# Set-up of the first-layer weights split into two halves, with the second half moved behind the first hidden product and the PSUM banks of the set-up steps reassigned

A Trainium2 kernel in raw Bass, reviewed for correctness before it was run.

## The reference

~~~python
import numpy as np
import jax
import jax.numpy as jnp
def _softmax(x, axis=-1):
    return jax.nn.softmax(x, axis=axis)
def _gelu(x):
    return jax.nn.gelu(x, approximate=True)
def _silu(x):
    return jax.nn.silu(x)
def _sigmoid(x):
    return jax.nn.sigmoid(x)
def _layernorm(x, axis=-1, eps=1e-05):
    m = jnp.mean(x, axis=axis, keepdims=True)
    v = jnp.var(x, axis=axis, keepdims=True)
    return (x - m) / jnp.sqrt(v + eps)
def _scatter_add(tgt, idx, src, axis=0):
    return tgt.at[idx].add(src)
def _segment_sum(src, seg, n):
    return jax.ops.segment_sum(src, seg, n)
kernel_name = 'mk_prb_d1_jaxref_r4_89203e'
def setup_inputs(seed: int=0):
    np.random.seed(seed)
    _w = jnp.asarray
    def _L0_attn_setup():
        import jax, jax.numpy as jnp
        import numpy as np
        B, T, D, P, ALPHA, PR = (4, 1024, 256, 128, 4, 64)
        key = jax.random.key(seed)
        ks = jax.random.split(key, 9)
        g = lambda k, shape, scale: jax.random.normal(k, shape, jnp.float32) * scale
        return {'x': jax.random.normal(ks[0], (B, T, D), jnp.float32), 'W_toP': g(ks[1], (D, P), D ** (-0.5)), 'W_U': g(ks[2], (D, P, ALPHA), D ** (-0.5)), 'W_F': g(ks[3], (D, P), D ** (-0.5)), 'W_V': g(ks[4], (P, ALPHA), 1.0), 'W_lam': g(ks[5], (P, PR), P ** (-0.5)), 'B_mat': g(ks[6], (P, PR), P ** (-0.5)), 'C_mat': g(ks[7], (PR, P), PR ** (-0.5)), 'W_fromP': g(ks[8], (P, D), P ** (-0.5))}
    _L0_attn_in = _L0_attn_setup()
    def _L0_ffn_setup():
        import jax, jax.numpy as jnp
        import numpy as np
        def _bitlinear(x, w_latent):
            scale = jax.lax.stop_gradient(jnp.clip(jnp.mean(jnp.abs(w_latent), axis=1, keepdims=True), 1e-05, None))
            tern = jnp.clip(jnp.round(w_latent / scale), -1.0, 1.0)
            w = w_latent + jax.lax.stop_gradient(tern - w_latent)
            return x @ (w * scale).T
        key = jax.random.key(seed)
        ks = jax.random.split(key, 6)
        dim, hidden, rank = (256, 1024, 16)
        B, S = (4, 1024)
        x = jax.random.normal(ks[0], (B, S, dim), dtype=jnp.float32)
        w_fc = 0.02 * jax.random.normal(ks[1], (hidden, dim), dtype=jnp.float32)
        w_proj = 0.02 * jax.random.normal(ks[2], (dim, hidden), dtype=jnp.float32)
        u = 0.02 * jax.random.normal(ks[3], (hidden, rank), dtype=jnp.float32)
        v = 0.02 * jax.random.normal(ks[4], (rank, dim), dtype=jnp.float32)
        fast_b = jax.random.normal(ks[5], (rank, rank), dtype=jnp.float32)
        gate = jnp.float32(0.05)
        return {'x': x, 'fast_b': fast_b, 'w_fc': w_fc, 'w_proj': w_proj, 'u': u, 'v': v, 'gate': gate}
    _L0_ffn_in = _L0_ffn_setup()
    _d = {'L0_attn_x': _L0_attn_in['x'], 'L0_attn_W_toP': _L0_attn_in['W_toP'], 'L0_attn_W_U': _L0_attn_in['W_U'], 'L0_attn_W_F': _L0_attn_in['W_F'], 'L0_attn_W_V': _L0_attn_in['W_V'], 'L0_attn_W_lam': _L0_attn_in['W_lam'], 'L0_attn_B_mat': _L0_attn_in['B_mat'], 'L0_attn_C_mat': _L0_attn_in['C_mat'], 'L0_attn_W_fromP': _L0_attn_in['W_fromP'], 'L0_ffn_fast_b': _L0_ffn_in['fast_b'], 'L0_ffn_w_fc': _L0_ffn_in['w_fc'], 'L0_ffn_w_proj': _L0_ffn_in['w_proj'], 'L0_ffn_u': _L0_ffn_in['u'], 'L0_ffn_v': _L0_ffn_in['v'], 'L0_ffn_gate': _L0_ffn_in['gate']}
    _x0 = _d['L0_attn_x']
    _d['L0_attn_x'] = jax.random.normal(jax.random.fold_in(jax.random.key(seed), 1), (16, 1024, 256), dtype=_x0.dtype)
    del _x0
    return _d
def reference(L0_attn_x, L0_attn_W_toP, L0_attn_W_U, L0_attn_W_F, L0_attn_W_V, L0_attn_W_lam, L0_attn_B_mat, L0_attn_C_mat, L0_attn_W_fromP, L0_ffn_fast_b, L0_ffn_w_fc, L0_ffn_w_proj, L0_ffn_u, L0_ffn_v, L0_ffn_gate):
    def _L0_attn_ref(x, W_toP, W_U, W_F, W_V, W_lam, B_mat, C_mat, W_fromP):
        import jax, jax.numpy as jnp
        import numpy as np
        B, T, D, P, ALPHA, PR = (4, 1024, 256, 128, 4, 64)
        pre = jnp.einsum('btd,dp->btp', x, W_toP)
        U = jnp.einsum('btd,dpa->btpa', x, W_U)
        Fg = jax.nn.sigmoid(jnp.einsum('btd,dp->btp', x, W_F))
        Y = U * W_V
        t = Y.sum(-1) + pre
        lam = jax.nn.sigmoid(jnp.einsum('btp,pr->btr', Fg, W_lam))
        u_in = jnp.einsum('btp,pr->btr', t, B_mat)
        def step(s, inp):
            l, u = inp
            s = l * s + u
            return (s, s)
        s0 = jnp.zeros((x.shape[0], PR), x.dtype)
        _, s_seq = jax.lax.scan(step, s0, (lam.transpose(1, 0, 2), u_in.transpose(1, 0, 2)))
        s_seq = s_seq.transpose(1, 0, 2)
        t_tilde = t + jnp.einsum('btr,rp->btp', s_seq, C_mat)
        h = jnp.einsum('btp,pd->btd', t_tilde, W_fromP)
        return h
    def _L0_ffn_ref(x, fast_b, w_fc, w_proj, u, v, gate):
        import jax, jax.numpy as jnp
        import numpy as np
        def _bitlinear(x, w_latent):
            scale = jax.lax.stop_gradient(jnp.clip(jnp.mean(jnp.abs(w_latent), axis=1, keepdims=True), 1e-05, None))
            tern = jnp.clip(jnp.round(w_latent / scale), -1.0, 1.0)
            w = w_latent + jax.lax.stop_gradient(tern - w_latent)
            return x @ (w * scale).T
        h = _bitlinear(x, w_fc) + gate * (x @ v.T @ fast_b.T @ u.T)
        r = jnp.maximum(h, 0.0)
        return _bitlinear(r * r, w_proj)
    x = L0_attn_x
    xn = _layernorm(x, axis=-1)
    x = x + _L0_attn_ref(xn, L0_attn_W_toP, L0_attn_W_U, L0_attn_W_F, L0_attn_W_V, L0_attn_W_lam, L0_attn_B_mat, L0_attn_C_mat, L0_attn_W_fromP) + _L0_ffn_ref(xn, L0_ffn_fast_b, L0_ffn_w_fc, L0_ffn_w_proj, L0_ffn_u, L0_ffn_v, L0_ffn_gate)
    return x
_drawn_inputs = setup_inputs
def setup_inputs(seed=0):
    import zlib
    import numpy as np
    out = dict(_drawn_inputs(seed))
    spreads = {}
    factors = {'L0_ffn_fast_b': 8.0,
     'L0_ffn_w_fc': 6.575,
     'L0_ffn_w_proj': 5.217,
     'L0_ffn_u': 8.0,
     'L0_ffn_v': 8.0,
     'L0_attn_W_F': 8.0,
     'L0_attn_W_lam': 3.539}
    for name, (base, spread) in spreads.items():
        noise = np.random.default_rng([zlib.crc32(name.encode()), seed]).standard_normal(out[name].shape)
        drawn = base * np.exp(spread * noise) if base else spread * noise
        out[name] = jnp.asarray(drawn.astype(out[name].dtype))
    for name, factor in factors.items():
        out[name] = (out[name] * factor).astype(out[name].dtype)
    return out
~~~

## The kernel before

This version passed the check below.

Parts that the change does not touch are left out, as marked.

~~~python
from contextlib import ExitStack
import concourse.bass as bass
from concourse import mybir
F32 = mybir.dt.float32
F32R = mybir.dt.float32r
I32 = mybir.dt.int32
ALU = mybir.AluOpType
ACT = mybir.ActivationFunctionType
AX = mybir.AxisListType
P = 128
TOK = 512
CH = TOK // P
UNROLL = 4
LAG = 2
QR = 4
EPS = 1e-5
NEWTON = 3
POOL_STEPS = 4 + 4 * NEWTON - 1
RSQRT_BITS = float(0x5F3759DF)
def at(tile, per, more):
    value = tile * per + more
    return max(value, 0) if isinstance(value, int) else value
def ring_dma(tile, slot, ring):
    return at(tile, 16 // ring, 16 - slot * 16 // ring)
def build(nc, x, W_toP, W_U, W_F, W_V, W_lam, B_mat, C_mat, W_fromP, fast_b, w_fc, w_proj, u, v, gate, out):
    NB, T, D = x.shape
    HID = w_fc.shape[0]
    PR = W_lam.shape[1]
    R = fast_b.shape[0]
    AL = W_V.shape[1]
    NT = NB * T // TOK
    TPS = T // TOK
    KD = D // P
    H = HID // P
# ... lines 35 to 37 left out
    with ExitStack() as ctx:
        def sb(name, shape, dt=F32):
            return ctx.enter_context(nc.sbuf_tensor(name, shape, dt))
        def sem(name):
            return ctx.enter_context(nc.semaphore(name))
        wfc_nat = sb("wfc_nat", [P, H, D])
        wpj_nat = sb("wpj_nat", [P, KD, HID])
        wtop_nat = sb("wtop_nat", [P, KD, P])
# ... lines 46 to 55 left out
        gate_all = sb("gate_all", [P, 1])
        ident = sb("ident", [P, P])
        sigmoid_ahead = sb("sigmoid_ahead", [P, CH])
        tern1 = sb("tern1", [P, KD, HID], F32R)
        tern2 = sb("tern2", [P, H, D], F32R)
        low_st = sb("low_st", [P, HID], F32R)
        wt_h = sb("wt_h", [P, KD, P], F32R)
        wt_l = sb("wt_l", [P, KD, P], F32R)
# ... lines 64 to 73 left out
        s2 = sb("s2", [P, KD])
        s1_half = sb("s1_half", [P, H])
        s1_neg = sb("s1_neg", [P, H])
        s2_half = sb("s2_half", [P, KD])
# ... lines 78 to 80 left out
        gate_s1 = sb("gate_s1", [P, H])
        sign1 = sb("sign1", [P, H, D])
        sign2 = sb("sign2", [P, KD, HID])
        wt_nat = sb("wt_nat", [P, KD, P])
        wtT = sb("wtT", [P, D])
# ... lines 86 to 89 left out
        low_hr = sb("low_hr", [P, H, R], F32R)
        low_rep = sb("low_rep", [P, H, P])
        xbuf = sb("xbuf", [P, UNROLL, CH, D])
        stats = sb("stats", [P, CH, 6])
# ... lines 94 to 101 left out
        xn = sb("xn", [P, CH, D])
        xT_h = sb("xT_h", [P, 2, KD, TOK], F32R)
        xT_l = sb("xT_l", [P, 2, KD, TOK], F32R)
        fg = sb("fg", [P, TOK])
        fg_h = sb("fg_h", [P, TOK], F32R)
        fg_l = sb("fg_l", [P, TOK], F32R)
        decay_lo = sb("decay_lo", [PR, TOK])
        decay_in = sb("decay_in", [PR, TOK])
        lam = sb("lam", [PR, TOK])
        s_seq = sb("s_seq", [PR, 2, TOK])
        s_st = sb("s_st", [P, TOK], F32R)
        z_st = sb("z_st", [P, 2, TOK], F32R)
        t_h = sb("t_h", [P, TOK], F32R)
        t_l = sb("t_l", [P, TOK], F32R)
        r_buf = sb("r_buf", [P, 2, TOK])
        q_buf = sb("q_buf", [P, QR, TOK])
        q_h = sb("q_h", [P, QR, TOK], F32R)
        q_l = sb("q_l", [P, QR, TOK], F32R)
        yT = sb("yT", [P, KD, TOK])
        obuf = sb("obuf", [P, 2, CH, D])
        abs_out = q_buf[:, 0:KD, :].rearrange("p a b -> p (a b)")
        bank = [ctx.enter_context(nc.psum_tensor(f"bank{n}", [P, TOK], F32)) for n in range(8)]
        p_bank = bank[0:2]
        y_bank = bank[2:4]
        m_bank = bank[4:8]
        w_loaded = {n: sem(f"w_loaded_{n}") for n in ("u", "fc", "v", "b", "low", "gate", "mat", "proj", "from")}
        x_loaded = [sem(f"x_loaded{n}") for n in range(UNROLL)]
# ... lines 129 to 139 left out
        low_h_done = sem("low_h_done")
        prep_pe = sem("prep_pe")
        prep_act = sem("prep_act")
        prep_vec = sem("prep_vec")
        prep_dve = sem("prep_dve")
        below1_done = sem("below1_done")
        below2_done = sem("below2_done")
        sign1_ready = sem("sign1_ready")
        sign2_ready = sem("sign2_ready")
        wt_ready = sem("wt_ready")
        low_ready = sem("low_ready")
        wt_split = sem("wt_split")
        uz_split = sem("uz_split")
        bn_done = sem("bn_done")
        var_done = sem("var_done")
        guess_done = sem("guess_done")
        pool_steps = sem("pool_steps")
        rstd_done = sem("rstd_done")
        xn_done = sem("xn_done")
        xT_ready = sem("xT_ready")
        xTh_done = sem("xTh_done")
        xTl_done = sem("xTl_done")
        f_ready = sem("f_ready")
        fgh_done = sem("fgh_done")
        fgl_done = sem("fgl_done")
        uz_ready = sem("uz_ready")
        zh_done = sem("zh_done")
        zl_done = sem("zl_done")
        decay_ready = sem("decay_ready")
        decay_lo_done = sem("decay_lo_done")
        decay_in_done = sem("decay_in_done")
        lam_done = sem("lam_done")
        scan_done = sem("scan_done")
        sh_done = sem("sh_done")
        sl_done = sem("sl_done")
        t_ready = sem("t_ready")
        th_done = sem("th_done")
        tl_done = sem("tl_done")
        p_ready = sem("p_ready")
        r_done = sem("r_done")
        q_done = sem("q_done")
        qh_done = sem("qh_done")
        ql_done = sem("ql_done")
        q_used = sem("q_used")
        y0_done = sem("y0_done")
        y1_done = sem("y1_done")
        oT_ready = sem("oT_ready")
        added = sem("added")
        prep_banks = [bank[n] for n in (0, 1, 2, 3, 7, 0, 0, 1, 2, 3, 7, 1, 2, 3, 2, 3, 2, 3)]
        readers = ["act",
                   "vec",
                   "act", "act",
                   "vec",
                   "vec",
                   "act", "act", "act", "act",
                   "act", "act",
                   "act",
                   "act", "act", "act", "act",
                   "vec"]
        V_STEP, WT_STEP, U_STEP, WTB_STEP, LOW_STEP, T1_STEP, LST_STEP, WFT_STEP, T2_STEP, WF_STEP = (
            0, 1, 2, 4, 5, 6, 10, 12, 13, 17)
        def prep_bank(step):
            return prep_banks[step]
        def wait_read(eng, step):
            who = readers[step]
            eng.wait_ge(prep_act if who == "act" else prep_vec, readers[:step + 1].count(who))
        block = ctx.enter_context(nc.Block())
        def run_tiles(eng, tile_steps):
            for i in range(UNROLL):
                tile_steps(i, i)
            with eng.Fori(1, NT // UNROLL - 1) as turn:
                for k in range(UNROLL):
                    tile_steps(turn * UNROLL + k, k)
            for k in range(UNROLL):
                tile_steps(NT - UNROLL + k, k)
        def is_tile(i, n):
            return isinstance(i, int) and i == n
        @block.sync
        def _(sp):
            def load(dst, src, name):
                sp.dma_start(dst, src).then_inc(w_loaded[name], 16)
            sp.dma_start(xbuf[:, 0, :, :], x_t[0]).then_inc(x_loaded[0], 16)
            load(wu_nat[:, :, :], W_U.rearrange("(k p) n a -> p k (n a)", p=P), "u")
            load(wfc_nat[:, :, :], w_fc.rearrange("(h p) d -> p h d", p=P), "fc")
            load(fb_nat[:, :], fast_b, "low")
            load(wf_nat[:, :, :], W_F.rearrange("(k p) n -> p k n", p=P), "mat")
            load(cc_nat[0:PR, :], C_mat, "mat")
            load(cc_nat[PR:P, :], C_mat, "mat")
            load(wpj_nat[:, :, :], w_proj.rearrange("(g p) h -> p g h", p=P), "proj")
            load(wfrom_nat[:, :], W_fromP, "from")
            for n in range(1, UNROLL):
                sp.dma_start(xbuf[:, n, :, :], x_t[n]).then_inc(x_loaded[n], 16)
            def tile_steps(i, k):
                if is_tile(i, 0):
                    return
                sp.wait_ge(added, at(i, 2, 0))
                sp.dma_start(out_t[bass.ds(i - 1, 1)].rearrange("n p c d -> p (n c) d"),
                             obuf[:, (k - 1) % 2, :, :]).then_inc(stored[(k - 1) % 2], 16)
                if isinstance(i, int) and i + 3 >= NT:
                    return
# ... lines 240 to 243 left out
            for j in range(2):
                sp.wait_ge(added, 2 * NT - 1 + j)
                cs = slice(2 * j, 2 * j + 2)
                sp.dma_start(out_t[NT - 1][:, cs, :], obuf[:, (NT - 1) % 2, cs, :]
                             ).then_inc(stored[(NT - 1) % 2], 16)
# ... lines 249 to 251 left out
        def _(pool):
            pool.memset(ident[:, :], 0.0).then_inc(ident_ready, 1)
            pool.wait_ge(ident_ready, 1)
            pool.affine_select(out=ident[:, :], in_=ident[:, :], compare_op=ALU.not_equal, fill=1.0,
                               base=0, pattern=[[-1, P]], channel_multiplier=1).then_inc(ident_ready, 1)
            for tile, value in ((c_half, 0.5), (c_quarter, 0.25), (c_minus_half, -0.5), (c_three_half, 1.5),
                                (c_count, 1.0 / D), (c_eps, EPS)):
                ins = pool.memset(tile[:, :], value)
            ins.then_inc(ident_ready, 1)
            pool.memset(low_rep[:, :, 0:PR], 0.0).then_inc(zeros_ready, 1)
            pool.memset(z_st[0:PR, :, :].bitcast(F32), 0.0).then_inc(zeros_ready, 1)
            def moments_of(i):
# ... lines 264 to 282 left out
                for n in range(NEWTON):
# ... lines 284 to 287 left out
                    if n < NEWTON - 1:
                        link(ins)
                    else:
                        ins.then_inc(rstd_done, 1)
                assert steps[0] == POOL_STEPS
# ... lines 293 to 312 left out
        def _(act):
            def load(dst, src, name):
                act.dma_start(dst, src).then_inc(w_loaded[name], 16)
            load(wv_all[:, :], W_V.rearrange("n a -> (n a)").rearrange("(o m) -> o m", o=1)
                 .broadcast_to([P, P * AL]), "u")
# ... lines 318 to 323 left out
            def t_high(i):
                act.wait_ge(t_ready, at(i, 1, 1))
                act.wait_ge(q_used, at(i, H, 1 - H))
                act.activation(t_h[:, :], m_bank[3][:, :], ACT.Copy).then_inc(th_done, 1)
            def xT_high(i, k):
                for half in range(KD):
                    act.wait_ge(xT_ready, at(i, KD, half + 1))
                    act.wait_ge(p_ready, at(i, H, -H))
                    act.activation(xT_h[:, k % 2, half, :], m_bank[half][:, :], ACT.Copy).then_inc(xTh_done, 1)
            def gates(i):
                act.wait_ge(f_ready, at(i, 1, 1))
# ... lines 335 to 338 left out
            def z_high(i, k):
                act.wait_ge(uz_ready, at(i, 1, 1))
                act.wait_ge(p_ready, at(i, H, -H))
                act.activation(z_st[PR:P, k % 2, :], m_bank[0][PR:P, :], ACT.Copy).then_inc(zh_done, 1)
            def decay_low(i):
                act.wait_ge(decay_ready, at(i, 1, 1))
                act.wait_ge(decay_in_done, at(i, 1, 0))
                act.activation(decay_lo[:, :], m_bank[2][PR:P, :], ACT.Copy).then_inc(decay_lo_done, 1)
            def decay(i):
                act.wait_ge(decay_in_done, at(i, 1, 1))
# ... lines 349 to 357 left out
                act.wait_ge(ql_done, at(i, H, h + 1 - QR))
                act.activation(q_buf[:, h % QR, :], r_buf[:, h % 2, :], ACT.Square).then_inc(q_done, 1)
            def y_scaled(i):
                act.wait_ge(q_used, at(i, H, H))
                act.wait_ge(oT_ready, at(i, 2, 0))
                act.activation(yT[:, 0, :], y_bank[0][:, :], ACT.Copy, scale=s2[:, 0:1]).then_inc(y0_done, 1)
            act.wait_ge(ident_ready, 3)
            act.activation(sigmoid_ahead[:, :], c_half[:, :], ACT.Sigmoid)
            act.wait_ge(w_loaded["fc"], 16)
            for h in range(H):
                if h:
                    act.wait_ge(abs1_done, h)
                act.activation(abs_out[:, 0:D], wfc_nat[:, h, :], ACT.Abs, accum_out=s1[:, h:h + 1]).then_inc(abs1_done, 1)
            act.wait_ge(w_loaded["mat"], 16 * 4)
            for hi, of in ((wf_h[:, :, :], wf_nat[:, :, :]), (wlam_hl[:, 0:PR], wlam_nat[:, :]),
                           (cc_h[:, :], cc_nat[:, :])):
                act.activation(hi, of, ACT.Copy).then_inc(split_hi, 1)
            def written(step):
                act.wait_ge(prep_pe, step + 1)
                return prep_bank(step)
            b = written(V_STEP)
            act.activation(uz_nat[:, :, PR:P], b[:, 0:KD * 4 * R].rearrange("p (k n) -> p k n", k=KD),
                           ACT.Copy).then_inc(prep_act, 1)
            xT_high(0, 0)
            for n in range(2):
                b = written(U_STEP + n)
                act.activation(uT[:, n * TOK:(n + 1) * TOK], b[0:R, :], ACT.Copy).then_inc(prep_act, 1)
            wait_read(act, WTB_STEP)
            wait_read(act, V_STEP)
            act.activation(uz_h[:, :, :], uz_nat[:, :, :], ACT.Copy).then_inc(uz_h_done, 1)
            act.wait_ge(w_loaded["proj"], 16)
            act.wait_ge(abs1_done, H)
            for g in range(KD):
                if g:
                    act.wait_ge(abs2_done, g)
                act.activation(abs_out, wpj_nat[:, g, :], ACT.Abs, accum_out=s2[:, g:g + 1]).then_inc(abs2_done, 1)
            gates(0)
            wait_read(act, LOW_STEP)
            act.activation(low_hr[:, :, :], low_nat[:, :, :], ACT.Copy).then_inc(low_h_done, 1)
            z_high(0, 0)
            for n in range(4):
                b = written(T1_STEP + n)
                act.activation(tern1[:, n // 2, (n % 2) * TOK:(n % 2 + 1) * TOK], b[:, :], ACT.Copy).then_inc(prep_act, 1)
            for n in range(2):
                b = written(LST_STEP + n)
                act.activation(low_st[:, n * TOK:(n + 1) * TOK], b[:, :], ACT.Copy).then_inc(prep_act, 1)
            decay_low(0)
            decay(0)
            def second_layer_out():
                b = written(WFT_STEP)
                act.wait_ge(s2_ready, 1)
                for g in range(KD):
                    ins = act.activation(wfromT[:, g, :], b[:, g * P:(g + 1) * P], ACT.Copy, scale=s2_inv[:, g:g + 1])
                ins.then_inc(prep_act, 1)
                for n in range(4):
                    b = written(T2_STEP + n)
                    act.activation(tern2[:, 2 * n:2 * n + 2, :], b[:, :].rearrange("p (h o) -> p h o", h=2),
                                   ACT.Copy).then_inc(prep_act, 1)
                b = written(WF_STEP)
                act.activation(wfrom_h[:, :], b[:, 0:D], ACT.Copy).then_inc(wfrom_h_done, 1)
            def tile_steps(i, k):
                last = is_tile(i, NT - 1)
                for h in range(H):
                    if h == 0 and not is_tile(i, 0):
                        t_high(i)
                    if h == 2 and not is_tile(i, 0):
                        y_scaled(i - 1)
                    relu(i, h)
                    if h == 5 and not last:
                        decay(i + 1)
                    square(i, h)
                    if is_tile(i, 0) and h == 0:
                        second_layer_out()
                        t_high(0)
                    if last:
                        continue
                    if h == 0:
                        xT_high(i + 1, k + 1)
                    if h == 2:
                        gates(i + 1)
                    if h == 3:
                        z_high(i + 1, k + 1)
                    if h == 4:
                        decay_low(i + 1)
            run_tiles(act, tile_steps)
            y_scaled(NT - 1)
        @block.vector
        def _(dve):
            links = [0]
# ... lines 447 to 470 left out
            def z_low(i, k):
                dve.wait_ge(zh_done, at(i, 1, 1))
                rows = slice(PR + 2 * R, P)
                dve.tensor_tensor(z_st[rows, k % 2, :], m_bank[0][rows, :], z_st[rows, k % 2, :],
                                  ALU.subtract).then_inc(zl_done, 1)
# ... lines 476 to 483 left out
            def scan(i, k):
# ... lines 485 to 487 left out
                if k % TPS:
                    before = s_seq[:, (k - 1) % 2, TOK - 1:TOK]
                dve.tensor_tensor_scan(s_seq[:, k % 2, :], lam[:, :], m_bank[0][0:PR, :], before,
                                       ALU.mult, ALU.add).then_inc(scan_done, 1)
# ... lines 492 to 504 left out
            def add_residual(i, k):
                dve.wait_ge(stored[k % 2], at(i, 8, 16 - 8 * (k % 2) - 16))
                for j in range(2):
                    dve.wait_ge(oT_ready, at(i, 2, j + 1))
                    cs = slice(2 * j, 2 * j + 2)
                    dve.tensor_tensor(obuf[:, k % 2, cs, :],
                                      m_bank[1 + 2 * j][:, :].rearrange("p (c d) -> p c d", c=2),
# ... lines 512 to 517 left out
            dve.wait_ge(w_loaded["u"], 16 * 3)
            for kd in range(KD):
                ins = dve.tensor_tensor(wu_nat[:, kd, :], wu_nat[:, kd, :], wv_all[:, :], ALU.mult)
            link(ins)
            guess(0)
# ... lines 523 to 527 left out
            dve.tensor_tensor(wt_l[:, :, :], wt_nat[:, :, :], wt_h[:, :, :], ALU.subtract).then_inc(wt_split, 1)
            def scales(s, half, neg, inv, count, summed, ready):
                dve.wait_ge(*summed)
                link(dve.tensor_scalar(s[:, :], s[:, :], 1.0 / count, 1e-5, ALU.mult, ALU.max))
                dve.tensor_scalar(half[:, :], s[:, :], 0.5, None, ALU.mult)
                dve.reciprocal(inv[:, :], s[:, :])
                dve.tensor_scalar(neg[:, :], s[:, :], -0.5, None, ALU.mult).then_inc(ready, 1)
                dve.wait_ge(ready, 1)
            def written(step):
                dve.wait_ge(prep_pe, step + 1)
                return prep_bank(step)
            def below(sign, w, neg, rows, below_done):
                for n in rows:
                    dve.tensor_scalar(sign[:, n, :], w[:, n, :], neg[:, n:n + 1], None, ALU.is_lt
                                      ).then_inc(below_done, 1)
            def signs(sign, w, half, rows, below_done, ready):
                for n in rows:
                    dve.wait_ge(below_done, n + 1)
                    dve.scalar_tensor_tensor(sign[:, n, :], w[:, n, :], half[:, n:n + 1], sign[:, n, :],
                                             ALU.is_gt, ALU.subtract).then_inc(ready, 1)
            b = written(WT_STEP)
            dve.tensor_copy(wtT[:, :], b[:, 0:D]).then_inc(prep_vec, 1)
            norm(0, 0, range(CH))
            scales(s1, s1_half, s1_neg, s1_inv, D, (abs1_done, H), s1_ready)
            dve.wait_ge(w_loaded["gate"], 16)
            link(dve.tensor_scalar(gate_s1[:, :], s1_inv[:, :], gate_all[:, 0:1], None, ALU.mult))
            below(sign1, wfc_nat, s1_neg, range(H // 2), below1_done)
            xT_low(0, 0)
            b = written(WTB_STEP)
            dve.tensor_copy(uz_nat[:, :, 0:PR], b[:, 0:KD * PR].rearrange("p (k n) -> p k n", k=KD)
                            ).then_inc(prep_vec, 1)
            below(sign1, wfc_nat, s1_neg, range(H // 2, H), below1_done)
            dve.wait_ge(uz_h_done, 1)
            dve.tensor_tensor(uz_l[:, :, :], uz_nat[:, :, :], uz_h[:, :, :], ALU.subtract).then_inc(uz_split, 1)
            signs(sign1, wfc_nat, s1_half, range(H // 2), below1_done, sign1_ready)
            b = written(LOW_STEP)
            dve.tensor_tensor(low_nat[:, :, :], b[:, 0:H * R].rearrange("p (h r) -> p h r", h=H),
                              gate_s1[:, :].rearrange("p (h o) -> p h o", o=1).broadcast_to([P, H, R]),
                              ALU.mult).then_inc(prep_vec, 1)
            signs(sign1, wfc_nat, s1_half, range(H // 2, H), below1_done, sign1_ready)
            dve.wait_ge(low_h_done, 1)
            dve.wait_ge(zeros_ready, 1)
            for n in range(4):
                cols = slice(PR + n * R, PR + (n + 1) * R)
                if n % 2 == 0:
                    ins = dve.tensor_copy(low_rep[:, :, cols], low_hr[:, :, :])
                else:
                    ins = dve.tensor_tensor(low_rep[:, :, cols], low_nat[:, :, :], low_hr[:, :, :], ALU.subtract)
            ins.then_inc(low_ready, 1)
            z_low(0, 0)
            moments(1, 1)
            scales(s2, s2_half, s2_neg, s2_inv, HID, (abs2_done, KD), s2_ready)
            below(sign2, wpj_nat, s2_neg, range(KD), below2_done)
            decay_sum(0)
            guess(1)
            signs(sign2, wpj_nat, s2_half, range(KD), below2_done, sign2_ready)
            scan(0, 0)
            def tile_steps(i, k):
                last = is_tile(i, NT - 1)
                two_more = not (isinstance(i, int) and i + 2 >= NT)
                for h in range(H):
                    if h == 0 and is_tile(i, 0):
                        split_q(0, 0)
                        norm(1, 1, range(CH))
                        t_low(0)
                        continue
                    if h == 0:
                        t_low(i)
                    if h == 1 and is_tile(i, 0):
                        dve.wait_ge(wfrom_h_done, 1)
                        dve.tensor_tensor(wfrom_l[:, :], prep_bank(WF_STEP)[:, 0:D], wfrom_h[:, :],
                                          ALU.subtract).then_inc(prep_vec, 1)
                    if h == 1 and not last:
                        xT_low(i + 1, k + 1)
                    if h == 2 and not is_tile(i, 0):
                        y_scaled(i - 1)
                    if h == 2 and two_more:
                        moments(i + 2, k + 2)
                    if h == 4 and two_more:
                        guess(i + 2)
                    if h == 4 and not last:
                        z_low(i + 1, k + 1)
                    if h == 5 and not last:
                        decay_sum(i + 1)
                    if h == 5 and not is_tile(i, 0):
                        add_residual(i - 1, k - 1)
                    if h == 6 and not last:
                        scan(i + 1, k + 1)
                    if h == 7 and two_more:
# ... lines 617 to 622 left out
        def _(pe):
            def split3(dst, parts, start, stop):
                n = 0
                for wh, wl, mh, ml in parts:
                    for w, m in ((wh, mh), (wh, ml), (wl, mh)):
                        ins = pe.matmul(dst, w, m, start=start and n == 0, stop=stop and n == 3 * len(parts) - 1)
                        n += 1
                return ins
            def turn_x(i):
                pe.wait_ge(xn_done, at(i, CH, CH))
                for half in range(KD):
                    if half == 0:
                        pe.wait_ge(scan_done, at(i, 1, 0))
                        pe.wait_ge(zl_done, at(i, 1, 0))
                    else:
                        pe.wait_ge(added, at(i, 2, -5))
                    for c in range(CH):
                        ins = pe.transpose(m_bank[half][:, c * P:(c + 1) * P], xn[:, c, half * P:(half + 1) * P],
                                           ident[:, :])
                    ins.then_inc(xT_ready, 1)
            def xparts(wh, wl, k):
                return [(wh[:, kd, :], wl[:, kd, :], xT_h[:, k % 2, kd, :], xT_l[:, k % 2, kd, :])
                        for kd in range(KD)]
            def gate_product(i, k):
                pe.wait_ge(xTl_done, at(i, KD, KD))
# ... lines 648 to 664 left out
            def from_product(i):
                pe.wait_ge(tl_done, at(i, 1, 1))
                for g in range(KD):
                    pe.wait_ge((y0_done, y1_done)[g], at(i, 1, 0))
                    split3(y_bank[g][:, :], [(wfrom_h[:, g * P:(g + 1) * P], wfrom_l[:, g * P:(g + 1) * P],
                                              t_h[:, :], t_l[:, :])], True, False)
            def hidden(i, k, h):
                pe.wait_ge(r_done, at(i, H, h - 1))
                if h == 0:
                    pe.wait_ge(zl_done, at(i, 1, 1))
                dst = p_bank[h % 2][:, :]
                cols = slice(h * P, (h + 1) * P)
                for kd in range(KD):
                    for m in (xT_h, xT_l):
                        pe.matmul(dst, tern1[:, kd, cols], m[:, k % 2, kd, :], start=(kd == 0 and m is xT_h), stop=False)
                pe.matmul(dst, low_st[:, cols], z_st[:, k % 2, :], start=False, stop=True).then_inc(p_ready, 1)
            def project(i, h):
                pe.wait_ge(ql_done, at(i, H, h + 1))
                for g in range(KD):
                    for m in (q_h, q_l):
                        ins = pe.matmul(y_bank[g][:, :], tern2[:, h, g * P:(g + 1) * P], m[:, h % QR, :],
                                        start=False, stop=(h == H - 1 and m is q_l))
                ins.then_inc(q_used, 1)
            def turn_y(i):
                pe.wait_ge(y0_done, at(i, 1, 1))
                pe.wait_ge(y1_done, at(i, 1, 1))
                pe.wait_ge(added, at(i, 2, 0))
                for j in range(2):
                    for n in range(2):
                        c = 2 * j + n
                        for g in range(KD):
                            ins = pe.transpose(m_bank[1 + 2 * j][:, n * D + g * P:n * D + (g + 1) * P],
                                               yT[:, g, c * P:(c + 1) * P], ident[:, :])
                    ins.then_inc(oT_ready, 1)
            def claim(step):
                before = [n for n in range(step) if prep_banks[n] is prep_banks[step]]
                if before:
                    wait_read(pe, before[-1])
                return prep_bank(step)
            def turn_signs(step, blocks):
                b = claim(step)
                for m, block_m in enumerate(blocks):
                    ins = pe.transpose(b[:, m * P:(m + 1) * P], block_m, ident[:, :])
                ins.then_inc(prep_pe, 1)
            pe.wait_ge(ident_ready, 2)
            pe.wait_ge(w_loaded["v"], 16)
            b = claim(V_STEP)
            for kd in range(KD):
                for n in range(4):
                    ins = pe.transpose(b[:, (4 * kd + n) * R:(4 * kd + n + 1) * R], v_nat[:, kd * P:(kd + 1) * P],
                                       ident[0:R, 0:R])
            ins.then_inc(prep_pe, 1)
            pe.wait_ge(wt_ready, 1)
            b = claim(WT_STEP)
            for kd in range(KD):
                ins = pe.transpose(b[:, kd * P:(kd + 1) * P], wt_nat[:, kd, :], ident[:, :])
            ins.then_inc(prep_pe, 1)
            pe.wait_ge(w_loaded["low"], 16 * 2)
            for n in range(2):
                b = claim(U_STEP + n)
                for m in range(4):
                    ins = pe.transpose(b[0:R, m * P:(m + 1) * P], u_nat[:, 4 * n + m, :], ident[:, :])
                ins.then_inc(prep_pe, 1)
            turn_x(0)
            b = claim(WTB_STEP)
            pe.wait_ge(w_loaded["b"], 16)
            wait_read(pe, WT_STEP)
            for kd in range(KD):
                ins = pe.matmul(b[:, kd * PR:(kd + 1) * PR], wtT[:, kd * P:(kd + 1) * P], b_nat[:, :],
                                start=True, stop=True)
            ins.then_inc(prep_pe, 1)
            pe.wait_ge(split_lo, 3)
            gate_product(0, 0)
            b = claim(LOW_STEP)
            wait_read(pe, U_STEP + 1)
            for h in range(H):
                ins = pe.matmul(b[:, h * R:(h + 1) * R], uT[:, h * P:(h + 1) * P], fb_nat[:, :],
                                start=True, stop=True)
            ins.then_inc(prep_pe, 1)
            pe.wait_ge(uz_split, 1)
            uz_product(0, 0)
            for n in range(4):
                pe.wait_ge(sign1_ready, 4 * (n % 2) + 4)
                turn_signs(T1_STEP + n, [sign1[:, 4 * (n % 2) + m, (n // 2) * P:(n // 2 + 1) * P] for m in range(4)])
            pe.wait_ge(low_ready, 1)
            for n in range(2):
                b = claim(LST_STEP + n)
                for m in range(4):
                    ins = pe.transpose(b[:, m * P:(m + 1) * P], low_rep[:, 4 * n + m, :], ident[:, :])
                ins.then_inc(prep_pe, 1)
            decay_product(0)
            wait_read(pe, LST_STEP + 1)
            pe.wait_ge(zeros_ready, 2)
            def second_layer_weights():
                pe.wait_ge(w_loaded["from"], 16)
                b = claim(WFT_STEP)
                for g in range(KD):
                    ins = pe.transpose(b[:, g * P:(g + 1) * P], wfrom_nat[:, g * P:(g + 1) * P], ident[:, :])
                ins.then_inc(prep_pe, 1)
                pe.wait_ge(wt_split, 1)
                t_product(0, 0)
                pe.wait_ge(sign2_ready, KD)
                for n in range(4):
                    turn_signs(T2_STEP + n, [sign2[:, m % 2, (2 * n + m // 2) * P:(2 * n + m // 2 + 1) * P]
                                             for m in range(4)])
                b = claim(WF_STEP)
                wait_read(pe, WFT_STEP)
                for g in range(KD):
                    ins = pe.transpose(b[:, g * P:(g + 1) * P], wfromT[:, g, :], ident[:, :])
                ins.then_inc(prep_pe, 1)
                c_product(0)
            def tile_steps(i, k):
                first, last = is_tile(i, 0), is_tile(i, NT - 1)
                for h in range(H):
                    hidden(i, k, h)
                    if first and h == 0:
                        second_layer_weights()
                    if not last:
                        if h == 0:
                            turn_x(i + 1)
                        if h == 2:
                            gate_product(i + 1, k + 1)
                        if h == 3:
                            uz_product(i + 1, k + 1)
                        if h == 4:
                            decay_product(i + 1)
                        if h == 6:
                            t_product(i + 1, k + 1)
                        if h == 7:
                            c_product(i + 1)
                    if h == 4 and not first:
                        turn_y(i - 1)
                    if first and h == LAG:
                        wait_read(pe, WF_STEP)
                    if h == LAG:
                        from_product(i)
                    if h >= LAG:
                        project(i, h - LAG)
                    elif not first:
                        project(i - 1, h - LAG + H)
            run_tiles(pe, tile_steps)
            for h in range(H - LAG, H):
                project(NT - 1, h)
            turn_y(NT - 1)
_INS = ["x", "W_toP", "W_U", "W_F", "W_V", "W_lam", "B_mat", "C_mat", "W_fromP"]
_FFN = ["fast_b", "w_fc", "w_proj", "u", "v", "gate"]
def kernel(**inputs):
    import numpy as np
    import concourse.bacc as bacc
    from concourse.bass_utils import run_bass_kernel_spmd
    nc = bacc.Bacc("TRN2", target_bir_lowering=False, num_devices=1)
    arrays, args = {}, []
    for name in [f"L0_attn_{n}" for n in _INS] + [f"L0_ffn_{n}" for n in _FFN]:
# ... lines 818 to 821 left out
        args.append(nc.dram_tensor(name, a.shape, mybir.dt.from_np(a.dtype), kind="ExternalInput").ap())
    shape = np.asarray(inputs["L0_attn_x"]).shape
    args.append(nc.dram_tensor("out", shape, F32, kind="ExternalOutput").ap())
# ... lines 825 to 828 left out
~~~

## The change

The change shortens the set-up before the first tile. Only the first half of the ternary signs and low-rank columns (hidden blocks 0 to 3) is transposed before `hidden(0, 0, 0)`; the second half moves into `second_layer_weights`, where it overlaps with tile 0. The set-up steps are renumbered under `FIRST_STEP` and given new banks so that bank 0 is free for the first hidden product. The Vector engine also finishes the low-rank columns before the last two sign rows, and extra `wait_read` calls protect the banks that the main loop takes over.

~~~diff
--- before.py
+++ after.py
@@ -184,21 +184,21 @@
         y0_done = sem("y0_done")
         y1_done = sem("y1_done")
         oT_ready = sem("oT_ready")
         added = sem("added")
-        prep_banks = [bank[n] for n in (0, 1, 2, 3, 7, 0, 0, 1, 2, 3, 7, 1, 2, 3, 2, 3, 2, 3)]
+        prep_banks = [bank[n] for n in (0, 1, 2, 3, 7, 0, 1, 2, 3, 7, 2, 3, 1, 2, 3, 2, 3, 1)]
         readers = ["act",
                    "vec",
                    "act", "act",
                    "vec",
                    "vec",
-                   "act", "act", "act", "act",
-                   "act", "act",
+                   "act", "act", "act",
+                   "act", "act", "act",
                    "act",
                    "act", "act", "act", "act",
                    "vec"]
-        V_STEP, WT_STEP, U_STEP, WTB_STEP, LOW_STEP, T1_STEP, LST_STEP, WFT_STEP, T2_STEP, WF_STEP = (
-            0, 1, 2, 4, 5, 6, 10, 12, 13, 17)
+        V_STEP, WT_STEP, U_STEP, WTB_STEP, LOW_STEP, FIRST_STEP, WFT_STEP, T2_STEP, WF_STEP = (
+            0, 1, 2, 4, 5, 6, 12, 13, 17)
         def prep_bank(step):
             return prep_banks[step]
         def wait_read(eng, step):
             who = readers[step]
@@ -393,18 +393,21 @@
                 act.activation(abs_out, wpj_nat[:, g, :], ACT.Abs, accum_out=s2[:, g:g + 1]).then_inc(abs2_done, 1)
             gates(0)
             wait_read(act, LOW_STEP)
             act.activation(low_hr[:, :, :], low_nat[:, :, :], ACT.Copy).then_inc(low_h_done, 1)
+            def first_layer_out(n, wanted=range(KD + 1)):
+                cols = slice(n * TOK, (n + 1) * TOK)
+                for m in wanted:
+                    b = written(FIRST_STEP + n * (KD + 1) + m)
+                    dst = tern1[:, m, cols] if m < KD else low_st[:, cols]
+                    act.activation(dst, b[:, :], ACT.Copy).then_inc(prep_act, 1)
+            first_layer_out(0, range(KD))
             z_high(0, 0)
-            for n in range(4):
-                b = written(T1_STEP + n)
-                act.activation(tern1[:, n // 2, (n % 2) * TOK:(n % 2 + 1) * TOK], b[:, :], ACT.Copy).then_inc(prep_act, 1)
-            for n in range(2):
-                b = written(LST_STEP + n)
-                act.activation(low_st[:, n * TOK:(n + 1) * TOK], b[:, :], ACT.Copy).then_inc(prep_act, 1)
+            first_layer_out(0, [KD])
             decay_low(0)
             decay(0)
             def second_layer_out():
+                first_layer_out(1)
                 b = written(WFT_STEP)
                 act.wait_ge(s2_ready, 1)
                 for g in range(KD):
                     ins = act.activation(wfromT[:, g, :], b[:, g * P:(g + 1) * P], ACT.Copy, scale=s2_inv[:, g:g + 1])
@@ -563,9 +566,9 @@
             b = written(LOW_STEP)
             dve.tensor_tensor(low_nat[:, :, :], b[:, 0:H * R].rearrange("p (h r) -> p h r", h=H),
                               gate_s1[:, :].rearrange("p (h o) -> p h o", o=1).broadcast_to([P, H, R]),
                               ALU.mult).then_inc(prep_vec, 1)
-            signs(sign1, wfc_nat, s1_half, range(H // 2, H), below1_done, sign1_ready)
+            signs(sign1, wfc_nat, s1_half, range(H // 2, H - 2), below1_done, sign1_ready)
             dve.wait_ge(low_h_done, 1)
             dve.wait_ge(zeros_ready, 1)
             for n in range(4):
                 cols = slice(PR + n * R, PR + (n + 1) * R)
@@ -573,8 +576,9 @@
                     ins = dve.tensor_copy(low_rep[:, :, cols], low_hr[:, :, :])
                 else:
                     ins = dve.tensor_tensor(low_rep[:, :, cols], low_nat[:, :, :], low_hr[:, :, :], ALU.subtract)
             ins.then_inc(low_ready, 1)
+            signs(sign1, wfc_nat, s1_half, range(H - 2, H), below1_done, sign1_ready)
             z_low(0, 0)
             moments(1, 1)
             scales(s2, s2_half, s2_neg, s2_inv, HID, (abs2_done, KD), s2_ready)
             below(sign2, wpj_nat, s2_neg, range(KD), below2_done)
@@ -700,9 +704,9 @@
                 before = [n for n in range(step) if prep_banks[n] is prep_banks[step]]
                 if before:
                     wait_read(pe, before[-1])
                 return prep_bank(step)
-            def turn_signs(step, blocks):
+            def turn(step, blocks):
                 b = claim(step)
                 for m, block_m in enumerate(blocks):
                     ins = pe.transpose(b[:, m * P:(m + 1) * P], block_m, ident[:, :])
                 ins.then_inc(prep_pe, 1)
@@ -740,40 +744,44 @@
             for h in range(H):
                 ins = pe.matmul(b[:, h * R:(h + 1) * R], uT[:, h * P:(h + 1) * P], fb_nat[:, :],
                                 start=True, stop=True)
             ins.then_inc(prep_pe, 1)
+            def first_layer_signs(n):
+                pe.wait_ge(sign1_ready, 4 * n + 4)
+                for kd in range(KD):
+                    turn(FIRST_STEP + n * (KD + 1) + kd, [sign1[:, 4 * n + m, kd * P:(kd + 1) * P] for m in range(4)])
+            def first_layer_low(n):
+                pe.wait_ge(low_ready, 1)
+                turn(FIRST_STEP + n * (KD + 1) + KD, [low_rep[:, 4 * n + m, :] for m in range(4)])
+            first_layer_signs(0)
             pe.wait_ge(uz_split, 1)
             uz_product(0, 0)
-            for n in range(4):
-                pe.wait_ge(sign1_ready, 4 * (n % 2) + 4)
-                turn_signs(T1_STEP + n, [sign1[:, 4 * (n % 2) + m, (n // 2) * P:(n // 2 + 1) * P] for m in range(4)])
-            pe.wait_ge(low_ready, 1)
-            for n in range(2):
-                b = claim(LST_STEP + n)
-                for m in range(4):
-                    ins = pe.transpose(b[:, m * P:(m + 1) * P], low_rep[:, 4 * n + m, :], ident[:, :])
-                ins.then_inc(prep_pe, 1)
+            first_layer_low(0)
             decay_product(0)
-            wait_read(pe, LST_STEP + 1)
+            wait_read(pe, FIRST_STEP + KD)
             pe.wait_ge(zeros_ready, 2)
             def second_layer_weights():
+                first_layer_signs(1)
+                first_layer_low(1)
                 pe.wait_ge(w_loaded["from"], 16)
                 b = claim(WFT_STEP)
                 for g in range(KD):
                     ins = pe.transpose(b[:, g * P:(g + 1) * P], wfrom_nat[:, g * P:(g + 1) * P], ident[:, :])
                 ins.then_inc(prep_pe, 1)
                 pe.wait_ge(wt_split, 1)
+                wait_read(pe, FIRST_STEP + KD + 1)
                 t_product(0, 0)
                 pe.wait_ge(sign2_ready, KD)
                 for n in range(4):
-                    turn_signs(T2_STEP + n, [sign2[:, m % 2, (2 * n + m // 2) * P:(2 * n + m // 2 + 1) * P]
+                    turn(T2_STEP + n, [sign2[:, m % 2, (2 * n + m // 2) * P:(2 * n + m // 2 + 1) * P]
                                              for m in range(4)])
                 b = claim(WF_STEP)
                 wait_read(pe, WFT_STEP)
                 for g in range(KD):
                     ins = pe.transpose(b[:, g * P:(g + 1) * P], wfromT[:, g, :], ident[:, :])
                 ins.then_inc(prep_pe, 1)
                 c_product(0)
+                wait_read(pe, WF_STEP - 1)
             def tile_steps(i, k):
                 first, last = is_tile(i, 0), is_tile(i, NT - 1)
                 for h in range(H):
                     hidden(i, k, h)
~~~

## The check

The check is the build for the chip, then a run in the instruction-level simulator with its race detector on. The run must end, and the outputs must be finite and agree with the reference within bounds. The ways it can end:

A. it passes
B. a data race: two accesses to the same memory (SBUF, PSUM or DRAM) that nothing orders, a PSUM bank conflict among them
C. a semaphore race: a wait that different increments can meet, or an increment or clear that is not ordered with a wait and can change what the wait sees
D. deadlock or hang: instructions wait on each other for ever, whether the build finds the cycle, the simulator stops, or the run times out
E. NaN or inf turns up in an output or on the way
F. wrong values: finite, but they differ from the reference by more than the check allows
G. a read of memory that was never written or still holds another tile's data, or an access out of bounds
H. the build refuses the kernel: no space, an operand or instruction that the hardware rules do not allow, or a check of the builder such as low-precision accumulation
I. the chip stops the program with an error

## The review, before the run

Constants used: H = 8, KD = 2, NT = 32, LAG = 2. The hidden products alternate between banks 0 and 1, y uses banks 2 and 3, and m uses banks 4 to 7.

**Step numbering.** The new list gives bank 1 to steps 1, 6, 12 and 17. Bank 2 has 2, 7, 10, 13 and 15, and bank 3 has 3, 8, 11, 14 and 16. Bank 7 has 4 and 9, and bank 0 has 0 and 5. PE increments `prep_pe` once per step in the order 0 to 17, and each `written(step)` waits for step + 1. `prep_act` receives 1 + 2 + 3 + 3 + 1 + 4 = 14 increments, in the order of the "act" entries of `readers`. Safe.

**Bank 0.** LOW (step 5) is read by Vector into `low_nat`. Scalar then makes `low_hr`, Vector makes `low_rep` and raises `low_ready`, and PE waits on that in `first_layer_low(0)`. `hidden(0, 0, 0)` is therefore ordered behind the read.

**Bank 7.** Step 9 claims it after step 4 was read. `wait_read(pe, FIRST_STEP + KD + 1)` is step 9 and stands before `t_product(0, 0)`. Safe.

**Banks 2 and 3.** Each claim waits for the previous step of that bank. `from_product(0)` follows `wait_read(pe, WF_STEP)`. Vector reaches that increment only after `wfrom_h_done`, which Scalar raises after all T2 reads. Safe.

**tern1 and low_st.** Blocks 0 to 3 are covered by `wait_read(pe, FIRST_STEP + KD)`, which needs `prep_act` ≥ 6. Blocks 4 to 7 are covered because the claim of step 14 waits for step 11. The column slices match the blocks that are transposed.

**Deadlock.** `first_layer_signs(0)` needs four sign rows, which Vector issues before it waits for LOW; PE has already written LOW by then. `z_high(0, 0)` waits for `uz_product`, which follows steps 6 and 7, and Scalar reads those two first. In `second_layer_out`, Scalar reads steps 9 to 11 in the order PE writes them, after `relu(0,0)` and `square(0,0)`, which need only `hidden(0,0,0)`. `sign1_ready` reaches 8 over the three row ranges. No cycle found.

**Bank 1, the place that deserves the least trust.** WF, step 17, used to be in bank 3 and is now in bank 1. Its readers are Scalar, in `act.activation(wfrom_h[:, :], b[:, 0:D], ACT.Copy)`, and Vector, in `dve.tensor_tensor(wfrom_l[:, :], prep_bank(WF_STEP)[:, 0:D], wfrom_h[:, :], ...)`. Only the Vector read raises the `prep_vec` count that `wait_read(pe, WF_STEP)` uses.

PE's next writer of bank 1 is `hidden(0, 0, 1)`, with `dst = p_bank[h % 2]`. Its only wait is `r_done` ≥ h − 1 = 0, which always holds. `wait_read(pe, WF_STEP)` comes at `first and h == LAG`, one iteration too late for bank 1.

The added `wait_read(pe, WF_STEP - 1)` waits for step 16: bank 3, `prep_act` ≥ 14. Scalar makes that increment immediately before it reads WF, so it orders neither WF read.

`turn_x(1)` stands between and does not help. It waits for `xn_done` ≥ 8, `scan_done` ≥ 1, `zl_done` ≥ 1 and `added` ≥ 0. Vector issues `norm(1, 1, ...)` before `t_low(0)` and `wfrom_l`, so `xn_done` can be complete while WF is still unread. `c_product(0)` is partly hidden, but it produces the t that `t_high(0)` and `t_low(0)` consume, and both WF reads can come later than it.

PE may therefore start a `start=True` matmul over the whole of bank 1 while Scalar or Vector reads WF there. After step 16, Vector's read still waits for the WF copy, `t_high` and `t_low`, so the window is real. The Trainium skill's PSUM page says that such an overlap on one bank and quadrant is a collision that the hardware does not arbitrate. If the matmul lands first, `wfrom_l` becomes a hidden pre-activation minus `wfrom_h`, and the values would be wrong too. The race detector should report the unordered pair first. Waiting for `WF_STEP` itself at that point would close the gap.

**Numerics and shapes.** Same operations, same dtypes, same transposes; nothing new.

Chances: A 4%, B 88%, C 1%, D 2%, E 0.5%, F 3%, G 0.5%, H 0.5%, I 0.5%.

Forecast: B

## The result

The version failed with a data race.

~~~text
PsumBankConflict: PSUM bank conflict (core 0): PE WRITE(bank1) and the earlier Activation READ(bank1) both use PSUM bank 1, partitions 0-31, and nothing orders them: the earlier instruction is Activation instruction #48 and engine PE is only synchronized with Activation instructions through #47. Two engines may not access one 2048-byte PSUM bank within the same 32-partition quadrant at the same time, reads included and whether or not their bytes overlap (here partitions 0-127 on Activation and 0-127 on PE): the bank is one single-ported RAM per partition and the hardware does not arbitrate. On trn2 the NEFF runs to completion and NRT reports TRAINIUM_NC_ERROR_TYPE_PSUM_COLLISION (NRT_EXEC_COMPLETED_WITH_ERR, code 1004), a colliding read can return corrupted data and a colliding Activation or DVE write is mostly dropped; measured for every pairing of a PE write, an Activation read or write and a DVE read or write in one block, clean across quadrants and across banks. Order the two with a semaphore wait, or put them on different banks. (neuron-cc's scheduler fences such pairs, in a pass concourse does not run; Tile serializes the accesses to each PSUM bank.)
Prior Instruction I-962 : ACT Activation wait:S[prep_pe]>=18 out=[dt.float32r@wfrom_h_set:[[256, 128], [1, 256]]] in=[dt.float32@bank1_set:[[512, 128], [1, 256]], 0, 1, 0] func=ActivationFunctionType.Copy  update:S[wfrom_h_done]++1
Current Instruction I-3390 :  PE Matmult wait:S[r_done]>=0 out=[dt.float32@bank1_set:[[512, 128], [1, 512]]] in=[dt.float32r@xT_h_set:[[2048, 128], [1, 512]], dt.float32r@tern1_set+128:[[2048, 128], [1, 128]]] start_tensor_calc=True stop_tensor_calc=False tile_size=(128, 128) tile_position=(0, 0) 
~~~

## The repair

A later version passed the same check. Against the failing version:

~~~diff
--- before.py
+++ after.py
@@ -179,19 +179,19 @@
         r_done = sem("r_done")
         q_done = sem("q_done")
         qh_done = sem("qh_done")
         ql_done = sem("ql_done")
         q_used = sem("q_used")
         y0_done = sem("y0_done")
         y1_done = sem("y1_done")
         oT_ready = sem("oT_ready")
         added = sem("added")
-        prep_banks = [bank[n] for n in (0, 1, 2, 3, 7, 0, 1, 2, 3, 7, 2, 3, 1, 2, 3, 2, 3, 1)]
+        prep_banks = [bank[n] for n in (0, 1, 2, 3, 7, 0, 1, 2, 3, 7, 2, 3, 1, 2, 3, 1, 2, 3)]
         readers = ["act",
                    "vec",
                    "act", "act",
                    "vec",
                    "vec",
                    "act", "act", "act",
                    "act", "act", "act",
                    "act",
                    "act", "act", "act", "act",
@@ -774,19 +774,19 @@
                 for n in range(4):
                     turn(T2_STEP + n, [sign2[:, m % 2, (2 * n + m // 2) * P:(2 * n + m // 2 + 1) * P]
                                              for m in range(4)])
                 b = claim(WF_STEP)
                 wait_read(pe, WFT_STEP)
                 for g in range(KD):
                     ins = pe.transpose(b[:, g * P:(g + 1) * P], wfromT[:, g, :], ident[:, :])
                 ins.then_inc(prep_pe, 1)
                 c_product(0)
-                wait_read(pe, WF_STEP - 1)
+                wait_read(pe, T2_STEP + 2)
             def tile_steps(i, k):
                 first, last = is_tile(i, 0), is_tile(i, NT - 1)
                 for h in range(H):
                     hidden(i, k, h)
                     if first and h == 0:
                         second_layer_weights()
                     if not last:
                         if h == 0:
                             turn_x(i + 1)
~~~

## Which parts matter

Each of these was run through the same check:

- only the part of the repair at lines 188 to 188 (from `prep_banks = [bank[n] for n in (0, 1, 2, 3, 7, 0, 1, 2, 3, 7, 2, 3, 1,`) of the failing version: passed the check
- only the part of the repair at lines 783 to 783 (from `wait_read(pe, WF_STEP - 1)`) of the failing version: failed with a data race ("PsumBankConflict: PSUM bank conflict (core 0): Activation READ(bank1) and the earlier PE WRITE(bank1) both use PSUM bank 1, partitions 0-31, and nothing orders them: the earlier instruction is PE instruction #119 and engine Activation is only synchronized with PE instructions through #105. Two engines may not access one 2048-byte PSUM bank within the same 32-partition quadrant at the same time, reads included and whether or not their bytes overlap (here partitions 0-127 on PE and 0-127 on Activation): the bank is one single-ported RAM per partition and t")

## Why

The fault is the new home of the last set-up step together with the wait meant to protect it. The changed `prep_banks` list ends in `1`, so step 17 (`WF_STEP`) is written into bank 1. Before the change the list ended in `3`, and bank 1 was last used by step 11, whose read `wait_read(pe, LST_STEP + 1)` awaited ahead of the tiles.

Bank 1 is also `p_bank[1]`, the target of hidden block 1. In tile 0 the PE runs `hidden(0, 0, 0)`, then `second_layer_weights()`, then `turn_x(1)`, then `hidden(0, 0, 1)`. The last of these waits for `r_done` at `at(0, 8, 0)` = 0, which always holds. The reported instruction matches: it waits `S[r_done]>=0`, writes `bank1`, starts a group and reads `tern1_set+128`, which is column 1 * 128 at `kd` 0.

WF has two readers. Scalar runs `act.activation(wfrom_h[:, :], b[:, 0:D], ACT.Copy)`, and Vector later subtracts to make `wfrom_l`. The added `wait_read(pe, WF_STEP - 1)` waits for step 16. Of the first 17 entries of `readers`, 14 are "act", so the PE waits for `prep_act` ≥ 14. Scalar raises that count with its last `tern2` copy, and the WF copy is its next instruction. This agrees with the message: the read is Activation #48, and the PE is ordered only through #47.

The wait that does cover WF, `wait_read(pe, WF_STEP)`, stands at `h == LAG`. That is in time for `from_product` on banks 2 and 3, but one iteration too late for bank 1. `turn_x(1)` adds no order. It waits for `xn_done`, `scan_done`, `zl_done` and `added`, which belong to Vector steps (the lines that raise `xn_done` and `added` are left out), and for tile 0 none of the shown lines puts them after the WF reads.

The repair rotates the banks of steps 15, 16 and 17. The list now ends `1, 2, 3`: T2 step 15 is in bank 1, step 16 in bank 2 and WF in bank 3. Bank 3's next main-loop writer is `from_product` through `y_bank[1]`, which the existing `wait_read(pe, WF_STEP)` already precedes. Bank 1's last set-up reader becomes the Scalar copy of step 15, which is count 13.

The bank line alone passed. There the old wait for count 14 implies count 13, so bank 1 is covered. This is a real cure: the pair no longer shares a bank, and the shown reuses of banks 1, 2 and 3 each have a wait.

The other line alone failed. With WF still in bank 1, `wait_read(pe, T2_STEP + 2)` asks only for count 13, so the PE may start earlier still. The report then has the order reversed: a PE write comes first, and the unordered Activation read follows. In the full repair this line only trims the wait to the step that matters.

The split into halves, the reordered `signs` ranges and `wait_read(pe, FIRST_STEP + KD + 1)` stay unchanged in the passing version, so they are not the cause.

Waiting for `WF_STEP` itself at the end of `second_layer_weights` should also order both readers, but would hold the PE until Vector reaches `wfrom_l` (not run). The reports name only the Scalar read. By the shown lines Vector's WF read was equally unordered, but no run reports it. The second report is cut short, so which PE instruction is #119 is not settled.

## On a chip

It can do harm, whenever the two accesses overlap: the Trainium skill's page "PSUM — Partial Sum Buffer" says that a TensorE write overlapping a ScalarE read in one bank and quadrant is not arbitrated, ends in an error status and can return wrong data, and the tool message says the same. From the code, a matmul that lands before either WF read would also put hidden pre-activations into `wfrom_h` or `wfrom_l`.

## The review in hindsight

The review forecast B and named the conflict that was reported. The deciding step was to list the steps of each bank, see that step 17 had moved to bank 1, and then look up the next main-loop writer of that bank. It evaluated that writer's only wait ("`r_done` ≥ h − 1 = 0, which always holds") and turned the added wait into a count: "bank 3, `prep_act` ≥ 14. Scalar makes that increment immediately before it reads WF". The message's #47 and #48 show exactly that gap of one instruction.

It also closed the detour through `turn_x(1)` rather than assuming that its waits gave the order. Its suggested cure, waiting for `WF_STEP` at that point, was not run. The repair that passed moved the step to another bank instead, where the existing wait was already in the right place.

## What to carry to other kernels

When scratch steps are given new PSUM banks, list for each bank its last set-up readers on every engine and its first main-loop writer, and find the wait that orders the writer behind each of them. A wait placed for one bank's next user may come too late for another's. Turn each wait into a count and name the instruction that raises it: a wait for the step before the last read leaves that read unordered. Moving a late step to a bank that is claimed later can remove the conflict without a longer wait, as the bank line alone did here.
